# A change to a kernel

A Trainium2 kernel in raw Bass. Each change is traced through the code before it is run; then its result is given, and at the end why.

## The inputs

From the reference program:

~~~python
kernel_name = 'mk_xattn_ffn_d1_seqx_r4_3efd0d'
~~~

The reference program's inputs, by name, type and shape:

~~~text
x: float32 [8, 256, 256]
ctx_1024: float32 [8, 120, 256]
L0_xattn_Wq: float32 [256, 1024]
L0_xattn_bq: float32 [1024]
L0_xattn_Wk: float32 [256, 1024]
L0_xattn_bk: float32 [1024]
L0_xattn_Wv: float32 [256, 1024]
L0_xattn_bv: float32 [1024]
L0_xattn_Wo: float32 [1024, 256]
L0_xattn_bo: float32 [256]
L0_ffn_clip_x: float32 [1]
L0_ffn_clip_down: float32 [1]
L0_ffn_w_gate: float32 [704, 256]
L0_ffn_w_up: float32 [704, 256]
L0_ffn_w_down: float32 [256, 704]
~~~

## The kernel

This version passes the check below. Parts that the changes do not touch are left out, as marked.

~~~python
from contextlib import ExitStack
import concourse.bass as bass
from concourse import mybir
P = 128
B, SQ, DM = 8, 256, 256
SK = 120
H, D = 16, 64
I = 704
KT = DM // P
PAIRS = B // 2
SLOTS = H // 2
QT = SQ // P
TP = 2 * QT
PT = TP * P
NT = B * QT
IT = (I + P - 1) // P
ILAST = I - (IT - 1) * P
CH = NT // TP
WSCALE = 8.0
SOFTMAX_SCALE = D ** -0.5 / (WSCALE * WSCALE)
MASKED = -1.0e30
QMAX = 127.0
ROUND = 1.5 * 2.0 ** 23
EPS = 1e-5
WCHUNKS = 4
WC = H * D // WCHUNKS
OUT_LAG = 5
HALF = SLOTS // 2
def build(nc, x, ctx_in, Wq, bq, Wk, bk, Wv, bv, Wo, bo, clip_x, clip_down, w_gate, w_up, w_down, out):
    f32, f16, bf16 = mybir.dt.float32, mybir.dt.float16, mybir.dt.bfloat16
    ALU, ACT, X = mybir.AluOpType, mybir.ActivationFunctionType, mybir.AxisListType.X
    ds = bass.ds
    with ExitStack() as stack:
        def sem(name):
            return stack.enter_context(nc.semaphore(name))
        def sb(name, shape, dt, scope=stack):
            return scope.enter_context(nc.sbuf_tensor(name, shape, dt))
        x_sb = sb("x_sb", [P, NT, DM], f32)
        ident = sb("ident", [P, P], f32)
# ... lines 40 to 45 left out
        bq_sb = sb("bq_sb", [P, SLOTS], f32)
# ... lines 47 to 74 left out
        W16 = {n: [sb(f"{n}_{part}", [P, KT, H * D], f16, attn) for part in ("hi", "lo")] for n in ("Wq", "Wk", "Wv")}
        Wo_f = sb("Wo_f", [P, SLOTS, DM], f32, attn)
        Wo16 = [sb(f"Wo_{part}", [P, SLOTS, DM], f16, attn) for part in ("hi", "lo")]
        bv_wide = sb("bv_wide", [P, SLOTS, P], f32, attn)
        xh = sb("xh", [P, TP, DM], f32, attn)
        xT = [sb(f"xT_{part}", [P, KT, NT * P], f16, attn) for part in ("hi", "lo")]
# ... lines 81 to 91 left out
        oT = [sb(f"oT_{part}", [P, SLOTS, PT], f16, attn) for part in ("hi", "lo")]
        stage = ExitStack()
        Wstage = {n: sb(f"{n}_stage", [P, KT, H * D], f32, stage) for n in ("Wq", "Wk", "Wv")}
# ... lines 95 to 114 left out
        banks = [stack.enter_context(nc.psum_tensor(f"bank{n}", [P, 512], f32)) for n in range(8)]
# ... lines 116 to 118 left out
        A_bank = banks[6]
        C_bank = banks[7]
# ... lines 121 to 125 left out
        w_scaled, w_hi, wq_lo, wkv_lo, wo_hi, wo_lo = sem("w_scaled"), sem("w_hi"), sem("wq_lo"), sem("wkv_lo"), sem("wo_hi"), sem("wo_lo")
# ... lines 127 to 134 left out
        aux_done, aux_hi, aux_lo = sem("aux_done"), sem("aux_hi"), sem("aux_lo")
        q_done, q_hi, q_lo = sem("q_done"), sem("q_hi"), sem("q_lo")
        kv_done, kv_hi, kv_lo = sem("kv_done"), sem("kv_hi"), sem("kv_lo")
# ... lines 138 to 147 left out
        o_done = [sem("o_done0"), sem("o_done1")]
        ot_done, ot_hi, ot_lo = sem("ot_done"), sem("ot_hi"), sem("ot_lo")
        out_done, out_added = sem("out_done"), sem("out_added")
# ... lines 151 to 159 left out
        block = stack.enter_context(nc.Block())
        def exists(it, j, d):
            return not (is_first(it) and j + d < 0) and not (
                isinstance(it, int) and it == PAIRS - 1 and j + d >= SLOTS)
        def slot_no(it, j, d):
            return it * SLOTS + (j + d)
        def first(it, j, d, n=1):
            return is_first(it) and j + d < n
        def out_tile(it, j):
            n = j - OUT_LAG
            return it * SLOTS + n, n // SLOTS, n % TP, (n % SLOTS) // TP
        def has_out(it, j):
            n = j - OUT_LAG
            return not (isinstance(it, int) and it == 0 and n < 0) and not (
                isinstance(it, int) and it == PAIRS - 1 and n >= SLOTS)
        def has_next_pair(it):
            return not (isinstance(it, int) and it == PAIRS - 1)
        AUX_STEPS = {3: 0, 4: 1, 5: 2}
        WT_STEPS = {2: ("gate", 0), 3: ("gate", 1), 4: ("up", 0), 5: ("up", 1), 6: ("down", 0), 7: ("down", 1)}
        X_bank = banks[2]
        def is_last(it):
            return isinstance(it, int) and it == PAIRS - 1
        def is_first(it):
            return isinstance(it, int) and it == 0
        def finishes(it, j):
            _, off, t, half = out_tile(it, j)
            return (off, t) if has_out(it, j) and half == 1 else None
        def run_steps(eng, step):
            for j in range(-2, SLOTS):
                step(0, j)
            with eng.Fori(1, PAIRS - 1) as it:
                for j in range(SLOTS):
                    step(it, j)
            for j in range(SLOTS + OUT_LAG):
                step(PAIRS - 1, j)
        SECOND_LN = 5
        def is_pair0(pair):
            return isinstance(pair, int) and pair == 0
        def tile_of(tensor, row):
            return tensor[:, ds(row, 1), :].rearrange("p a d -> p (a d)")
        def n_q(it, j):
            return slot_no(it, j, 2) + 1
        def int_view(name):
            if name == "down":
                return w_int[name][:, :].rearrange("p (t n) -> p t n", t=KT)[:, :, 0:I]
            return w_int[name][:, :].rearrange("p (t n) -> p t n", t=IT)
        def xq_bank(g):
            return banks[4 + g % 2][:, :].bitcast(bf16)
        def h_half(g):
            return h[:, g // 2].rearrange("p i t -> p (i t)")[:, (g % 2) * (IT * PT // 2):(g % 2 + 1) * (IT * PT // 2)]
        @block.sync
        def _(sp):
# ... lines 212 to 229 left out
            with nc.sync.Fori(1, PAIRS) as pair:
                sp.wait_ge(aux_done, pair * 3)
                sp.dma_start(ctx_sb[:, :, :], ctx_v[:, ds(pair * 2, 2), :]).then_inc(ctx_in_s, 16)
            out_v = out.rearrange("b (t p) d -> p (b t) d", p=P)
            for t in range(NT // 2):
# ... lines 235 to 238 left out
        def _(pool):
            count = [0]
            def link(ins):
                count[0] += 1
                ins.then_inc(pool_chain, 1)
                pool.wait_ge(pool_chain, count[0])
# ... lines 245 to 256 left out
            def first_rstd(tiles, nth):
                pool.wait_ge(stats_done, nth)
                link(nc.gpsimd.tensor_scalar(xveps[:, tiles], xmv[:, tiles, 1], EPS, None, ALU.add))
                nc.gpsimd.tensor_tensor(xrstd[:, tiles], xveps[:, tiles], minus_half[:, tiles], ALU.pow).then_inc(rstd_done, 1)
            def second_rstd(pair):
                pool.wait_ge(mv_done, pair + 1)
                pool.sem_inc(pool_waited, 1)
                nc.gpsimd.tensor_scalar(veps[:, :], mv[:, :, 1], EPS, None, ALU.add).then_inc(veps_done, 1)
                pool.wait_ge(veps_done, pair + 1)
                nc.gpsimd.tensor_tensor(rstd[:, :], veps[:, :], minus_half[:, 0:TP], ALU.pow).then_inc(pool_rstd, 1)
            def add_bias(pair):
                pool.wait_ge(bo_done, 1)
                pool.wait_ge(ln_done, pair + 1)
                xs = x_sb[:, ds(pair * TP, TP), :]
                nc.gpsimd.tensor_tensor(xs, xs, bo_all[:, :].unsqueeze(1).broadcast_to((P, TP, DM)),
                                        ALU.add).then_inc(xb_done, 1)
            def weights_low(c):
                cols = slice(c * WC, (c + 1) * WC)
                for i, n in ((1, "Wk"), (2, "Wv")):
                    pool.wait_ge(w_hi, 3 * c + i + 1)
                    nc.gpsimd.tensor_tensor(W16[n][1][:, :, cols], Wstage[n][:, :, cols], W16[n][0][:, :, cols],
                                            ALU.subtract).then_inc(wkv_lo, 1)
            first_rstd(slice(0, TP), 1)
            weights_low(0)
            def step(it, j):
                if exists(it, j, 1):
                    n, ring = slot_no(it, j, 1), (j + 1) % 2
                    if first(it, j, 1):
                        pool.wait_ge(consts_done, 5)
                    for hd in range(2):
                        pool.wait_ge(exp_done[hd], n + 1)
                        if not first(it, j, 1, 2):
                            pool.wait_ge(t_done[hd], n - 1)
                        nc.gpsimd.tensor_tensor(prob16[:, ring, hd, 0], prob[:, ring, hd],
                                                ones[:, 0:SK].unsqueeze(1).broadcast_to((P, 4, SK)),
                                                ALU.mult).then_inc(split_hi[hd], 1)
                        pool.wait_ge(split_hi[hd], n + 1)
                        nc.gpsimd.tensor_tensor(prob16[:, ring, hd, 1], prob[:, ring, hd], prob16[:, ring, hd, 0],
                                                ALU.subtract).then_inc(split_lo[hd], 1)
                if is_first(it) and j == -1:
                    first_rstd(slice(TP, NT), 2)
                if is_first(it) and j in (-2, 0, 2):
                    weights_low(j // 2 + 2)
                if is_first(it) and j == 3:
                    add_bias(0)
                if has_next_pair(it) and j == 4:
                    add_bias(it + 1)
                if not is_first(it) and j == SECOND_LN:
                    second_rstd(it - 1)
                if is_last(it) and j in (0, 1, 2):
                    pool.wait_ge(wscale_done, 1)
                    w, at, tiles, width = ((wg_f, 0, IT, DM), (wu_f, IT, IT, DM), (wd_f, 2 * IT, KT, I))[j]
                    for i in range(tiles):
                        last = nc.gpsimd.tensor_scalar(w[:, i, 0:width], w[:, i, 0:width], wrecip[:, at + i:at + i + 1],
                                                       ROUND, ALU.mult, ALU.add)
                    last.then_inc(wround_done, 1)
# ... lines 313 to 323 left out
        def _(act):
            act.wait_ge(bias_in, 16 * 6)
            nc.scalar.activation(clip_exp[:, :], clips[:, :], ACT.Exp, scale=-1.0).then_inc(clip_exp_done, 1)
            def aux(n, what, pair, bank=X_bank):
                act.wait_ge(aux_done, n + 1)
                if what < 2:
                    nc.scalar.activation(xT[0][:, what, ds(pair * PT, PT)], bank[:, :], ACT.Copy).then_inc(aux_hi, 1)
                else:
                    nc.scalar.activation(cT[0][:, :, :], bank[:, 0:KT * 2 * SK].rearrange("p (t n) -> p t n", t=KT),
                                         ACT.Copy).then_inc(aux_hi, 1)
            def weights_hi(c):
                act.wait_ge(w_in[c], 48)
                cols = slice(c * WC, (c + 1) * WC)
                nc.scalar.activation(W16["Wq"][0][:, :, cols], Wstage["Wq"][:, :, cols], ACT.Copy,
                                     scale=WSCALE).then_inc(w_hi, 1)
                for i, n in ((1, "Wk"), (2, "Wv")):
                    nc.scalar.activation(Wstage[n][:, :, cols], Wstage[n][:, :, cols], ACT.Copy, scale=WSCALE).then_inc(w_scaled, 1)
                for i, n in ((1, "Wk"), (2, "Wv")):
                    act.wait_ge(w_scaled, 2 * c + i)
                    nc.scalar.activation(W16[n][0][:, :, cols], Wstage[n][:, :, cols], ACT.Copy).then_inc(w_hi, 1)
            for what in range(3):
                aux(what, what, 0, banks[2 + what])
            weights_hi(0)
            act.wait_ge(wo_in, 16)
            nc.scalar.activation(Wo16[0][:, :, :], Wo_f[:, :, :], ACT.Copy, scale=WSCALE).then_inc(wo_hi, 1)
            def exps(it, j, hd):
                n, ring = slot_no(it, j, 1), (j + 1) % 2
                act.wait_ge(bias_done[hd], n + 1)
                if not first(it, j, 1, 2):
                    act.wait_ge(split_lo[hd], n - 1)
                for u in range(4):
                    last = nc.scalar.activation(prob[:, ring, hd, u], S_bank[hd][:, u * SK:(u + 1) * SK], ACT.Exp,
                                                bias=exp_bias[:, ring, hd, u:u + 1], scale=SOFTMAX_SCALE)
                last.then_inc(exp_done[hd], 1)
            def step(it, j):
                if exists(it, j, -1):
                    m = slot_no(it, j, -1)
                    act.wait_ge(ot_done, m + 1)
                    nc.scalar.activation(oT[0][:, (j - 1) % SLOTS, :], A_bank[:, :], ACT.Copy).then_inc(ot_hi, 1)
                if has_next_pair(it) and (j - 1) in AUX_STEPS:
                    aux((it + 1) * 3 + AUX_STEPS[j - 1], AUX_STEPS[j - 1], it + 1)
                if exists(it, j, 2):
                    n, ring, slot = slot_no(it, j, 2), j % 2, (j + 2) % SLOTS
                    act.wait_ge(kv_done, n + 1)
                    if first(it, j, 2):
                        act.wait_ge(bias_scaled, 1)
                        act.wait_ge(consts_done, 5)
                    nc.scalar.activation(k[0][:, ring, :], C_bank[:, 0:2 * SK], ACT.Identity, bias=bk_sb[:, slot:slot + 1])
                    nc.scalar.activation(v[0][:, (slot // 2) % 2, slot % 2, :, 0:D],
                                         C_bank[0:SK, 2 * SK:2 * SK + WC].rearrange("p (a d) -> p a d", d=D),
                                         ACT.Copy).then_inc(kv_hi, 1)
                if exists(it, j, 1):
                    exps(it, j, 0)
                if exists(it, j, 0):
                    act.wait_ge(t_done[1], slot_no(it, j, 0) + 1)
                    nc.scalar.activation(probT[:, 1], T_bank[1][0:SK, :].rearrange("p (a u c) -> p a u c", a=2, u=4),
                                         ACT.Copy).then_inc(pT_done[1], 1)
                if exists(it, j, 2):
                    act.wait_ge(q_done, n_q(it, j))
                    nc.scalar.activation(q[0][:, j % 2, :], A_bank[:, :], ACT.Identity,
                                         bias=bq_sb[:, (j + 2) % SLOTS:(j + 2) % SLOTS + 1]).then_inc(q_hi, 1)
                if exists(it, j, 1):
                    exps(it, j, 1)
                if is_first(it) and j in (-2, 0, 2):
                    weights_hi(j // 2 + 2)
                if is_first(it) and j == -1:
                    act.wait_ge(bo_psum, 1)
                    nc.scalar.activation(bo_all[:, :], PV_bank[1][:, 0:DM], ACT.Copy).then_inc(bo_done, 1)
            run_steps(nc.scalar, step)
            act.wait_ge(scale_done, 1)
            for g in range(CH):
                xs = xh2[:, g * TP:(g + 1) * TP, :]
                nc.scalar.activation(xs, xs, ACT.Copy, bias=ROUND, scale=scales[:, 1:2]).then_inc(xr_done, 1)
            act.wait_ge(gscale_done, 1)
            for n in range(CH * IT):
                act.wait_ge(gate_done, n + 1)
                if n >= 2:
                    act.wait_ge(h_done, n - 1)
                nc.scalar.activation(sil[:, n % 2, :], banks[n % 2][:, :], ACT.Silu,
                                     scale=gscale[:, n % IT:n % IT + 1]).then_inc(sil_done, 1)
            act.wait_ge(scale_done, 2)
            for g in range(2 * CH):
                nc.scalar.activation(h_half(g), h_half(g), ACT.Copy, bias=ROUND, scale=scales[:, 3:4]).then_inc(hr_done, 1)
        @block.vector
        def _(dve):
            count = [0]
            def link(ins):
                count[0] += 1
                ins.then_inc(dve_chain, 1)
                dve.wait_ge(dve_chain, count[0])
            def first_stats(t0, t1):
                for t in range(t0, t1):
                    last = nc.vector.bn_stats(xstats[:, t], x_sb[:, t, :])
                link(last)
                for t in range(t0, t1):
                    last = nc.vector.bn_aggr(xmv[:, t], xstats[:, t])
                last.then_inc(stats_done, 1)
            def normalise(pair):
                if is_pair0(pair):
                    dve.wait_ge(rstd_done, 1)
                else:
                    dve.wait_ge(rstd_done, 2)
                    dve.wait_ge(aux_done, 3 * pair)
                for t in range(TP):
                    row = pair * TP + t
                    last = nc.vector.tensor_scalar(xh[:, t, :], tile_of(x_sb, row), tile_of(xmv, row)[:, 0:1],
                                                   xrstd[:, ds(row, 1)], ALU.subtract, ALU.mult)
                last.then_inc(ln_done, 1)
            def aux(n, what, pair, bank=X_bank):
                dve.wait_ge(aux_hi, n + 1)
                if what < 2:
                    nc.vector.tensor_tensor(xT[1][:, what, ds(pair * PT, PT)], bank[:, :],
                                            xT[0][:, what, ds(pair * PT, PT)], ALU.subtract).then_inc(aux_lo, 1)
                else:
                    nc.vector.tensor_tensor(cT[1][:, :, :], bank[:, 0:KT * 2 * SK].rearrange("p (t n) -> p t n", t=KT),
                                            cT[0][:, :, :], ALU.subtract).then_inc(aux_lo, 1)
            def wq_low(c):
                dve.wait_ge(w_hi, 3 * c + 1)
                cols = slice(c * WC, (c + 1) * WC)
                nc.vector.scalar_tensor_tensor(out=W16["Wq"][1][:, :, cols], in0=Wstage["Wq"][:, :, cols], scalar=WSCALE,
                                               in1=W16["Wq"][0][:, :, cols], op0=ALU.mult, op1=ALU.subtract).then_inc(wq_lo, 1)
            dve.wait_ge(x_in[0], 16)
            first_stats(0, TP)
# ... lines 447 to 450 left out
            dve.wait_ge(ident_done, 2)
            nc.vector.tensor_copy(ident16[:, :], ident[:, :]).then_inc(consts_done, 1)
            nc.vector.tensor_copy(identb[:, :], ident[:, :]).then_inc(consts_done, 1)
            for what in range(3):
                aux(what, what, 0, banks[2 + what])
# ... lines 456 to 463 left out
            last.then_inc(bv_wide_done, 1)
            def row_maxima(it, j, hd):
                n, ring = slot_no(it, j, 1), (j + 1) % 2
                dve.wait_ge(s_done[hd], n + 1)
                nc.vector.tensor_reduce(row_max[:, ring, hd], S_bank[hd][:, 0:4 * SK].rearrange("p (u k) -> p u k", u=4),
                                        X, ALU.max).then_inc(max_done[hd], 1)
                dve.wait_ge(max_done[hd], n + 1)
                nc.vector.tensor_scalar(exp_bias[:, ring, hd], row_max[:, ring, hd], -SOFTMAX_SCALE, None,
                                        ALU.mult).then_inc(bias_done[hd], 1)
            def divide(it, j, hd):
                n = slot_no(it, j, 0)
                pv = PV_bank[hd][:, 0:4 * (D + 1)].rearrange("p (u c) -> p u c", u=4)
                dve.wait_ge(pv_done[hd], n + 1)
                nc.vector.reciprocal(rden[:, hd], pv[:, :, D]).then_inc(rden_done[hd], 1)
                dve.wait_ge(rden_done[hd], n + 1)
                nc.vector.tensor_tensor(o[:, :, hd, :], pv[:, :, 0:D], rden[:, hd].unsqueeze(2).broadcast_to((P, 4, D)),
                                        ALU.mult).then_inc(o_done[hd], 1)
            def add_out(it, j):
                n, off, t, half = out_tile(it, j)
                dve.wait_ge(out_done, n + 1)
                if half == 0:
                    dve.wait_ge(xb_done, it + off + 1)
                else:
                    dve.wait_ge(out_added, n - TP + 1)
                row = tile_of(x_sb, (it + off) * TP + t)
                nc.vector.scalar_tensor_tensor(out=row, in0=C_bank[:, 0:DM], scalar=1.0 / WSCALE, in1=row,
                                               op0=ALU.mult, op1=ALU.add).then_inc(out_added, 1)
            def second_stats(it, off, t):
                dve.wait_ge(out_added, (it + off) * SLOTS + TP + t + 1)
                dve.sem_inc(dve_waited, 1)
                nc.vector.bn_stats(stats[:, t], tile_of(x_sb, (it + off) * TP + t)).then_inc(bn2_done, 1)
                if t == TP - 1:
                    dve.wait_ge(bn2_done, (it + off + 1) * TP)
                    dve.sem_inc(dve_waited, 1)
                    for i in range(TP):
                        last = nc.vector.bn_aggr(mv[:, i], stats[:, i])
                    last.then_inc(mv_done, 1)
            def second_normalise(pair):
                dve.wait_ge(pool_rstd, pair + 1)
                for t in range(TP):
                    row = pair * TP + t
                    last = nc.vector.tensor_scalar(tile_of(xh2, row), tile_of(x_sb, row), mv[:, t, 0:1], rstd[:, t:t + 1],
                                                   ALU.subtract, ALU.mult)
                last.then_inc(xh2_done, 1)
            def second_peak(pair):
                dve.wait_ge(xh2_done, pair + 1)
                nc.vector.tensor_reduce(xpeak[:, ds(pair, 1)], xh2[:, ds(pair * TP, TP), :].rearrange("p t d -> p (t d)"), X,
                                        ALU.max, apply_absolute_value=True).then_inc(xpeak_done, 1)
            def weight_work(it, j):
                if is_first(it) and j == 3:
                    dve.wait_ge(ffn_w_in, 16 * 5)
                    nc.vector.memset(wg_f[ILAST:P, IT - 1, :], 1.0).then_inc(pad_done, 1)
                    nc.vector.memset(wu_f[ILAST:P, IT - 1, :], 1.0).then_inc(pad_done, 1)
                    nc.vector.memset(wdT[ILAST:P, IT - 1, :], 0.0).then_inc(pad_done, 1)
                    dve.wait_ge(pad_done, 3)
                if is_first(it) and j in (3, 4, 5):
                    at, w = ((0, wg_f[:, :, :]), (IT, wu_f[:, :, :]), (2 * IT, wd_f[:, :, 0:I]))[j - 3]
                    tiles = KT if j == 5 else IT
                    nc.vector.tensor_reduce(wscale[:, at:at + tiles], w, X, ALU.max, apply_absolute_value=True).then_inc(wmax_done, 1)
                if is_first(it) and j == 6:
                    dve.wait_ge(wmax_done, 3)
                    link(nc.vector.tensor_scalar(wscale[:, :], wscale[:, :], 1.0 / QMAX, None, ALU.mult))
                    nc.vector.reciprocal(wrecip[:, :], wscale[:, :]).then_inc(wscale_done, 1)
                    for i in range(KT):
                        last = nc.vector.tensor_scalar(diag[:, i, :], ident[:, :], wscale[:, 2 * IT + i:2 * IT + i + 1], None, ALU.mult)
                    last.then_inc(diag_done, 1)
                    dve.wait_ge(clip_exp_done, 1)
                    link(nc.vector.tensor_scalar(clip_scale[:, :], clip_exp[:, :], 1.0, None, ALU.add))
                    link(nc.vector.reciprocal(clip_scale[:, :], clip_scale[:, :]))
                    link(nc.vector.tensor_scalar(clip_scale[:, :], clip_scale[:, :], 1.0 / QMAX, None, ALU.mult))
                if is_last(it) and j in (1, 2, 3):
                    dve.wait_ge(wround_done, j)
                    name, w = (("gate", wg_f[:, :, :]), ("up", wu_f[:, :, :]), ("down", wd_f[:, :, 0:I]))[j - 1]
                    nc.vector.tensor_scalar(int_view(name), w, ROUND, None, ALU.subtract).then_inc(wint_done, 1)
            def transposed_weight(it, j):
                if is_last(it) and (j - 1) in WT_STEPS:
                    name, kt = WT_STEPS[j - 1]
                    dve.wait_ge(wT_psum, j - min(WT_STEPS))
                    bank = X_bank[:, :].bitcast(bf16)
                    if name == "down":
                        nc.vector.tensor_copy(wdT[:, 0:IT - 1, kt * P:(kt + 1) * P],
                                              bank[:, 0:(IT - 1) * P].rearrange("p (i c) -> p i c", c=P))
                        nc.vector.tensor_copy(wdT[0:ILAST, IT - 1, kt * P:(kt + 1) * P],
                                              bank[0:ILAST, (IT - 1) * P:IT * P]).then_inc(wT_done, 1)
                    else:
                        dst = wgT if name == "gate" else wuT
                        nc.vector.memset(dst[:, kt, I:IT * P], 0.0)
                        nc.vector.tensor_copy(dst[:, kt, 0:I], bank[:, 0:I]).then_inc(wT_done, 1)
                if is_last(it) and j == max(WT_STEPS) + 2:
                    dve.wait_ge(wds_psum, 1)
                    nc.vector.tensor_copy(wd_scale_all[:, :], X_bank[:, 0:DM]).then_inc(wds_done, 1)
            def step(it, j):
                if exists(it, j, -1):
                    m = slot_no(it, j, -1)
                    dve.wait_ge(ot_hi, m + 1)
                    nc.vector.tensor_tensor(oT[1][:, (j - 1) % SLOTS, :], A_bank[:, :], oT[0][:, (j - 1) % SLOTS, :],
                                            ALU.subtract).then_inc(ot_lo, 1)
                if has_next_pair(it) and (j - 1) in AUX_STEPS:
                    aux((it + 1) * 3 + AUX_STEPS[j - 1], AUX_STEPS[j - 1], it + 1)
                transposed_weight(it, j)
                if exists(it, j, 2):
                    n, ring, slot = slot_no(it, j, 2), j % 2, (j + 2) % SLOTS
                    dve.wait_ge(kv_hi, n + 1)
                    nc.vector.scalar_tensor_tensor(out=k[1][:, ring, :], in0=C_bank[:, 0:2 * SK], scalar=bk_sb[:, slot:slot + 1],
                                                   in1=k[0][:, ring, :], op0=ALU.add, op1=ALU.subtract)
                    nc.vector.tensor_tensor(v[1][:, (slot // 2) % 2, slot % 2, :, 0:D],
                                            C_bank[0:SK, 2 * SK:2 * SK + WC].rearrange("p (a d) -> p a d", d=D),
                                            v[0][:, (slot // 2) % 2, slot % 2, :, 0:D], ALU.subtract).then_inc(kv_lo, 1)
                if exists(it, j, 1):
                    row_maxima(it, j, 0)
                    row_maxima(it, j, 1)
                if exists(it, j, 0):
                    dve.wait_ge(t_done[0], slot_no(it, j, 0) + 1)
                    nc.vector.tensor_copy(probT[:, 0], T_bank[0][0:SK, :].rearrange("p (a u c) -> p a u c", a=2, u=4))\
                        .then_inc(pT_done[0], 1)
                weight_work(it, j)
                if exists(it, j, 0) and not first(it, j, 0, 0):
                    divide(it, j, 0)
                if exists(it, j, 2):
                    dve.wait_ge(q_hi, n_q(it, j))
                    nc.vector.scalar_tensor_tensor(out=q[1][:, j % 2, :], in0=A_bank[:, :],
                                                   scalar=bq_sb[:, (j + 2) % SLOTS:(j + 2) % SLOTS + 1],
                                                   in1=q[0][:, j % 2, :], op0=ALU.add, op1=ALU.subtract).then_inc(q_lo, 1)
                if exists(it, j, 0):
                    divide(it, j, 1)
                if has_out(it, j):
                    add_out(it, j)
                if is_first(it) and j in (-2, 0, 2):
                    wq_low(j // 2 + 2)
                if is_first(it) and j == -2:
                    dve.wait_ge(wo_hi, 1)
                    nc.vector.scalar_tensor_tensor(out=Wo16[1][:, :, :], in0=Wo_f[:, :, :], scalar=WSCALE, in1=Wo16[0][:, :, :],
                                                   op0=ALU.mult, op1=ALU.subtract).then_inc(wo_lo, 1)
                    for p in range(1, PAIRS):
                        dve.wait_ge(x_in[p], 16)
                    first_stats(TP, NT)
                if has_next_pair(it) and j == 1:
                    normalise(it + 1)
                if finishes(it, j):
                    second_stats(it, *finishes(it, j))
                if not is_first(it) and j == SECOND_LN + 1:
                    second_normalise(it - 1)
                if not is_first(it) and j == SECOND_LN + 2:
                    second_peak(it - 1)
            run_steps(nc.vector, step)
            second_normalise(PAIRS - 1)
            second_peak(PAIRS - 1)
            dve.wait_ge(xpeak_done, PAIRS)
            nc.vector.tensor_reduce(peak[:, 0:1], xpeak[:, :], X, ALU.max).then_inc(peak_done, 1)
            def spread_scale(which):
                dve.wait_ge(peak_psum, which + 1)
                link(nc.vector.tensor_reduce(peak_row[:, 2 * which + 1:2 * which + 2], banks[7][0:1, 0:P], X, ALU.max))
                link(nc.vector.tensor_scalar(peak_row[:, 2 * which:2 * which + 1], peak_row[:, 2 * which + 1:2 * which + 2],
                                             clip_scale[:, which:which + 1], None, ALU.mult))
                nc.vector.reciprocal(peak_row[:, 2 * which + 1:2 * which + 2], peak_row[:, 2 * which:2 * which + 1])\
                    .then_inc(prow_done, 1)
                dve.wait_ge(scale_psum, which + 1)
                nc.vector.tensor_copy(scales[:, 2 * which:2 * which + 2], banks[7][:, 0:2]).then_inc(scale_done, 1)
# ... lines 622 to 624 left out
            for g in range(CH + 1):
                if g < CH:
                    dve.wait_ge(xc_done, g + 1)
                    nc.vector.tensor_scalar(xq[:, g * TP:(g + 1) * TP, :], xh2[:, g * TP:(g + 1) * TP, :], ROUND, None,
                                            ALU.subtract).then_inc(xq_done, 1)
                if g:
                    dve.wait_ge(xqT_psum, g)
                    nc.vector.tensor_copy(xqT[:, :, (g - 1) * PT:g * PT],
                                          xq_bank(g - 1).rearrange("p (t n) -> p t n", t=KT)).then_inc(xqT_done, 1)
            def smallest(n):
                dve.wait_ge(h_done, n + 1)
                nc.vector.tensor_reduce(lows[:, n:n + 1], h[:, n // IT, n % IT, :], X, ALU.min,
                                        negate=True).then_inc(low_done, 1)
# ... lines 638 to 652 left out
            def output(n):
                dve.wait_ge(down_done, n + 1)
                ys = y[:, 2 * n:2 * n + 2, :]
                nc.vector.scalar_tensor_tensor(out=ys, in0=banks[n % 4][:, :].rearrange("p (t d) -> p t d", t=2),
                                               scalar=scales[:, 2:3], in1=wd_scale_all[:, :].unsqueeze(1).broadcast_to((P, 2, DM)),
                                               op0=ALU.mult, op1=ALU.mult).then_inc(y_done, 1)
                dve.wait_ge(y_done, n + 1)
                nc.vector.tensor_tensor(ys, ys, x_sb[:, 2 * n:2 * n + 2, :], ALU.add).then_inc(res_done, 1)
            for g in range(2 * CH):
                dve.wait_ge(hc_done, g + 1)
                nc.vector.tensor_scalar(hq[:, g // 2].rearrange("p i t -> p (i t)")[:, (g % 2) * (IT * PT // 2):(g % 2 + 1) * (IT * PT // 2)],
                                        h_half(g), ROUND, None, ALU.subtract).then_inc(hq_done, 1)
                if g % 2 == 0 and g >= 2:
                    output(g - 2)
# ... lines 667 to 670 left out
        def _(pe):
            def three(out_ap, lhs, rhs, start, stop):
                passes = ((0, 0), (0, 1), (1, 0))
                for n, (a, b) in enumerate(passes):
                    last = nc.tensor.matmul(out_ap, lhs(a), rhs(b), start=start and n == 0, stop=stop and n == 2)
                return last
            def aux(n, what, pair, bank=X_bank):
                if what < 2:
                    pe.wait_ge(ln_done, pair + 1)
                    for t in range(TP):
                        last = nc.tensor.transpose(bank[:, t * P:(t + 1) * P], xh[:, t, what * P:(what + 1) * P], ident[:, :])
                else:
                    pe.wait_ge(ctx_in_s, (pair + 1) * 16)
                    for kt in range(KT):
                        for b in range(2):
                            at = (kt * 2 + b) * SK
                            last = nc.tensor.transpose(bank[:, at:at + SK], ctx_sb[:, b, kt * P:(kt + 1) * P],
                                                       ident[0:SK, 0:SK])
                last.then_inc(aux_done, 1)
            pe.wait_ge(ident_done, 2)
            for what in range(3):
                aux(what, what, 0, banks[2 + what])
            pe.wait_ge(bias_in, 16 * 6)
            nc.tensor.transpose(S_bank[1][:, 0:3 * SLOTS], bias_rows[:, :], ident[0:3 * SLOTS, 0:3 * SLOTS]).then_inc(bias_cols, 1)
            pe.wait_ge(aux_lo, 3)
            def step(it, j):
                if exists(it, j, -1):
                    m = slot_no(it, j, -1)
                    for hd in range(2):
                        pe.wait_ge(o_done[hd], m + 1)
                    pe.wait_ge(q_lo, slot_no(it, j, 1) + 1 if exists(it, j, 1) else PAIRS * SLOTS)
                    for t in range(TP):
                        b, qt = t // QT, t % QT
                        last = nc.tensor.transpose(A_bank[:, t * P:(t + 1) * P],
                                                   o[:, qt * 2 + b].rearrange("p h d -> p (h d)"), ident[:, :])
                    last.then_inc(ot_done, 1)
                if exists(it, j, 2):
                    n, slot, off = slot_no(it, j, 2), (j + 2) % SLOTS, (j + 2) // SLOTS
                    cols = slice(slot * P, (slot + 1) * P)
                    if is_first(it):
                        pe.wait_ge(wkv_lo, 2 * (slot // 2) + 2 if off == 0 else 2 * WCHUNKS)
                    if has_out(it, j - 1):
                        pe.wait_ge(out_added, out_tile(it, j - 1)[0] + 1)
                    elif not first(it, j, 2):
                        pe.wait_ge(kv_lo, n)
                    if off:
                        pe.wait_ge(aux_lo, (it + 2) * 3)
                    for kt in range(KT):
                        three(C_bank[:, 0:2 * SK], lambda a: W16["Wk"][a][:, kt, cols],
                              lambda a: cT[a][:, kt, :], kt == 0, kt == KT - 1)
                    b, vcols = slot % 2, slice((slot // 2) * WC, (slot // 2 + 1) * WC)
                    for kt in range(KT):
                        last = three(C_bank[0:SK, 2 * SK:2 * SK + WC], lambda a: cT[a][:, kt, b * SK:(b + 1) * SK],
                                     lambda a: W16["Wv"][a][:, kt, vcols], kt == 0, kt == KT - 1)
                    last.then_inc(kv_done, 1)
                if exists(it, j, 1):
                    n, ring = slot_no(it, j, 1), (j + 1) % 2
                    pe.wait_ge(q_lo, n + 1)
                    pe.wait_ge(kv_lo, n + 1)
                    if first(it, j, 1):
                        pe.wait_ge(consts_done, 5)
                    for hd in range(2):
# ... lines 733 to 743 left out
                        last.then_inc(s_done[hd], 1)
                if exists(it, j, 0):
                    n, ring = slot_no(it, j, 0), j % 2
                    for hd in range(2):
                        pe.wait_ge(split_lo[hd], n + 1)
                        if not first(it, j, 0):
                            pe.wait_ge(pT_done[hd], n)
                        if hd == 0 and has_next_pair(it) and (j - 1) in AUX_STEPS:
                            pe.wait_ge(aux_lo, (it + 1) * 3 + AUX_STEPS[j - 1] + 1)
                        if hd == 0 and is_last(it) and (j - 1) in WT_STEPS:
                            pe.wait_ge(wT_done, j - min(WT_STEPS))
                        for part in range(2):
                            for u in range(4):
                                at = (part * 4 + u) * P
                                last = nc.tensor.transpose(T_bank[hd][0:SK, at:at + P], prob16[:, ring, hd, part, u], ident16[:, :])
                        last.then_inc(t_done[hd], 1)
                if exists(it, j, 2):
                    n, slot, off = slot_no(it, j, 2), (j + 2) % SLOTS, (j + 2) // SLOTS
                    cols = slice(slot * P, (slot + 1) * P)
                    if is_first(it):
                        pe.wait_ge(wq_lo, slot // 2 + 1 if off == 0 else WCHUNKS)
                    if exists(it, j, -1):
                        pe.wait_ge(ot_lo, slot_no(it, j, -1) + 1)
                    elif not first(it, j, 2):
                        pe.wait_ge(q_lo, n)
                    for kt in range(KT):
                        last = three(A_bank[:, :], lambda a: W16["Wq"][a][:, kt, cols],
                                     lambda a: xT[a][:, kt, ds((it + off) * PT, PT)], kt == 0, kt == KT - 1)
                    last.then_inc(q_done, 1)
                if exists(it, j, 0):
                    n = slot_no(it, j, 0)
                    if first(it, j, 0):
                        pe.wait_ge(bo_done, 1)
                    if exists(it, j, 1):
                        pe.wait_ge(kv_lo, slot_no(it, j, 1) + 1)
                    for hd in range(2):
                        pe.wait_ge(pT_done[hd], n + 1)
                        if not first(it, j, 0):
                            pe.wait_ge(o_done[hd], n)
                        for u in range(4):
                            b, head = u % 2, 2 * (j % 2) + hd
                            at = u * (D + 1)
                            last = three(PV_bank[hd][:, at:at + D + 1], lambda a: probT[:, hd, a, u],
                                         lambda a: v[a][:, (j // 2) % 2, b, head, :], True, True)
                        last.then_inc(pv_done[hd], 1)
                if has_out(it, j):
                    n, _, t, half = out_tile(it, j)
                    pe.wait_ge(ot_lo, slot_no(it, j, -2) + 1 if exists(it, j, -2) else PAIRS * SLOTS)
                    if is_first(it) and j == OUT_LAG:
                        pe.wait_ge(wo_lo, 1)
                    if exists(it, j, 2):
                        pe.wait_ge(kv_lo, slot_no(it, j, 2) + 1)
                    else:
                        pe.wait_ge(out_added, n)
                    for i in range(HALF):
                        slot = half * HALF + i
                        last = three(C_bank[:, 0:DM], lambda a: oT[a][:, slot, t * P:(t + 1) * P],
                                     lambda a: Wo16[a][:, slot, :], i == 0, i == HALF - 1)
                    last.then_inc(out_done, 1)
                if is_first(it) and j == -2:
                    pe.wait_ge(bv_wide_done, 1)
                    pe.wait_ge(wo_in, 16)
                    for s in range(SLOTS):
                        nc.tensor.matmul(PV_bank[1][:, 0:DM], bv_wide[:, s, :], Wo_f[:, s, :], start=s == 0, stop=False)
                    nc.tensor.matmul(PV_bank[1][:, 0:DM], ones[0:1, :], bo_row[:, :], start=False, stop=True).then_inc(bo_psum, 1)
                if has_next_pair(it) and j in AUX_STEPS:
                    pe.wait_ge(pT_done[0], slot_no(it, j, 0) + 1)
                    aux((it + 1) * 3 + AUX_STEPS[j], AUX_STEPS[j], it + 1)
                if is_last(it) and j in WT_STEPS:
                    name, kt = WT_STEPS[j]
                    pe.wait_ge(wint_done, ("gate", "up", "down").index(name) + 1)
                    pe.wait_ge(pT_done[0], slot_no(it, j, 0) + 1)
                    bank = X_bank[:, :].bitcast(bf16)
                    for i in range(IT):
# ... lines 818 to 827 left out
            def spread_scale(which):
                pe.wait_ge(peak_done, which + 1)
                nc.tensor.transpose(banks[7][0:1, 0:P], peak[:, which:which + 1], ident[:, :]).then_inc(peak_psum, 1)
                pe.wait_ge(prow_done, which + 1)
                nc.tensor.matmul(banks[7][:, 0:2], ones[0:1, :], peak_row[:, 2 * which:2 * which + 2],
                                 start=True, stop=True).then_inc(scale_psum, 1)
# ... lines 834 to 866 left out
_INS = ['x', 'ctx_1024', 'L0_xattn_Wq', 'L0_xattn_bq', 'L0_xattn_Wk', 'L0_xattn_bk', 'L0_xattn_Wv', 'L0_xattn_bv',
        'L0_xattn_Wo', 'L0_xattn_bo', 'L0_ffn_clip_x', 'L0_ffn_clip_down', 'L0_ffn_w_gate', 'L0_ffn_w_up', 'L0_ffn_w_down']
def kernel(**inputs):
# ... lines 870 to 875 left out
    for name in _INS:
        a = np.ascontiguousarray(inputs[name])
        arrays[f"in_{name}"] = a
        args.append(nc.dram_tensor(f"in_{name}", a.shape, mb.dt.from_np(a.dtype), kind="ExternalInput").ap())
    out = nc.dram_tensor("out", (B, SQ, DM), mb.dt.float32, kind="ExternalOutput").ap()
# ... lines 881 to 884 left out
~~~

## The check

Each version is built for the chip and then run in the instruction-level simulator with its race detector on. The run must end, and the outputs must be finite and agree with the reference within bounds. A version can fail by a data race, a semaphore race, a deadlock, NaN or inf, wrong values, a read of memory that it has not written, or a refusal by the build. The simulator fills memory that was never written with NaN and refuses most reads of bytes that still belong to an earlier tile.

## Change 1, to the kernel above

~~~diff
--- before.py
+++ after.py
@@ -174,7 +174,7 @@
                 isinstance(it, int) and it == PAIRS - 1 and n >= SLOTS)
         def has_next_pair(it):
             return not (isinstance(it, int) and it == PAIRS - 1)
-        AUX_STEPS = {3: 0, 4: 1, 5: 2}
+        AUX_STEPS = {2: 0, 3: 1, 4: 2}
         WT_STEPS = {2: ("gate", 0), 3: ("gate", 1), 4: ("up", 0), 5: ("up", 1), 6: ("down", 0), 7: ("down", 1)}
         X_bank = banks[2]
         def is_last(it):
@@ -356,10 +356,6 @@
                                                 bias=exp_bias[:, ring, hd, u:u + 1], scale=SOFTMAX_SCALE)
                 last.then_inc(exp_done[hd], 1)
             def step(it, j):
-                if exists(it, j, -1):
-                    m = slot_no(it, j, -1)
-                    act.wait_ge(ot_done, m + 1)
-                    nc.scalar.activation(oT[0][:, (j - 1) % SLOTS, :], A_bank[:, :], ACT.Copy).then_inc(ot_hi, 1)
                 if has_next_pair(it) and (j - 1) in AUX_STEPS:
                     aux((it + 1) * 3 + AUX_STEPS[j - 1], AUX_STEPS[j - 1], it + 1)
                 if exists(it, j, 2):
@@ -378,12 +374,16 @@
                     act.wait_ge(t_done[1], slot_no(it, j, 0) + 1)
                     nc.scalar.activation(probT[:, 1], T_bank[1][0:SK, :].rearrange("p (a u c) -> p a u c", a=2, u=4),
                                          ACT.Copy).then_inc(pT_done[1], 1)
+                if exists(it, j, -1):
+                    m = slot_no(it, j, -1)
+                    act.wait_ge(ot_done, m + 1)
+                    nc.scalar.activation(oT[0][:, (j - 1) % SLOTS, :], A_bank[:, :], ACT.Copy).then_inc(ot_hi, 1)
+                if exists(it, j, 1):
+                    exps(it, j, 1)
                 if exists(it, j, 2):
                     act.wait_ge(q_done, n_q(it, j))
                     nc.scalar.activation(q[0][:, j % 2, :], A_bank[:, :], ACT.Identity,
                                          bias=bq_sb[:, (j + 2) % SLOTS:(j + 2) % SLOTS + 1]).then_inc(q_hi, 1)
-                if exists(it, j, 1):
-                    exps(it, j, 1)
                 if is_first(it) and j in (-2, 0, 2):
                     weights_hi(j // 2 + 2)
                 if is_first(it) and j == -1:
@@ -553,14 +553,11 @@
                     dve.wait_ge(wds_psum, 1)
                     nc.vector.tensor_copy(wd_scale_all[:, :], X_bank[:, 0:DM]).then_inc(wds_done, 1)
             def step(it, j):
-                if exists(it, j, -1):
-                    m = slot_no(it, j, -1)
-                    dve.wait_ge(ot_hi, m + 1)
-                    nc.vector.tensor_tensor(oT[1][:, (j - 1) % SLOTS, :], A_bank[:, :], oT[0][:, (j - 1) % SLOTS, :],
-                                            ALU.subtract).then_inc(ot_lo, 1)
                 if has_next_pair(it) and (j - 1) in AUX_STEPS:
                     aux((it + 1) * 3 + AUX_STEPS[j - 1], AUX_STEPS[j - 1], it + 1)
                 transposed_weight(it, j)
+                if exists(it, j, 1):
+                    row_maxima(it, j, 0)
                 if exists(it, j, 2):
                     n, ring, slot = slot_no(it, j, 2), j % 2, (j + 2) % SLOTS
                     dve.wait_ge(kv_hi, n + 1)
@@ -570,24 +567,22 @@
                                             C_bank[0:SK, 2 * SK:2 * SK + WC].rearrange("p (a d) -> p a d", d=D),
                                             v[0][:, (slot // 2) % 2, slot % 2, :, 0:D], ALU.subtract).then_inc(kv_lo, 1)
                 if exists(it, j, 1):
-                    row_maxima(it, j, 0)
                     row_maxima(it, j, 1)
                 if exists(it, j, 0):
                     dve.wait_ge(t_done[0], slot_no(it, j, 0) + 1)
                     nc.vector.tensor_copy(probT[:, 0], T_bank[0][0:SK, :].rearrange("p (a u c) -> p a u c", a=2, u=4))\
                         .then_inc(pT_done[0], 1)
-                weight_work(it, j)
-                if exists(it, j, 0) and not first(it, j, 0, 0):
-                    divide(it, j, 0)
-                if exists(it, j, 2):
-                    dve.wait_ge(q_hi, n_q(it, j))
-                    nc.vector.scalar_tensor_tensor(out=q[1][:, j % 2, :], in0=A_bank[:, :],
-                                                   scalar=bq_sb[:, (j + 2) % SLOTS:(j + 2) % SLOTS + 1],
-                                                   in1=q[0][:, j % 2, :], op0=ALU.add, op1=ALU.subtract).then_inc(q_lo, 1)
-                if exists(it, j, 0):
-                    divide(it, j, 1)
+                if exists(it, j, -1):
+                    m = slot_no(it, j, -1)
+                    dve.wait_ge(ot_hi, m + 1)
+                    nc.vector.tensor_tensor(oT[1][:, (j - 1) % SLOTS, :], A_bank[:, :], oT[0][:, (j - 1) % SLOTS, :],
+                                            ALU.subtract).then_inc(ot_lo, 1)
                 if has_out(it, j):
                     add_out(it, j)
+                if exists(it, j, 0):
+                    divide(it, j, 0)
+                    divide(it, j, 1)
+                weight_work(it, j)
                 if is_first(it) and j in (-2, 0, 2):
                     wq_low(j // 2 + 2)
                 if is_first(it) and j == -2:
@@ -605,6 +600,11 @@
                     second_normalise(it - 1)
                 if not is_first(it) and j == SECOND_LN + 2:
                     second_peak(it - 1)
+                if exists(it, j, 2):
+                    dve.wait_ge(q_hi, n_q(it, j))
+                    nc.vector.scalar_tensor_tensor(out=q[1][:, j % 2, :], in0=A_bank[:, :],
+                                                   scalar=bq_sb[:, (j + 2) % SLOTS:(j + 2) % SLOTS + 1],
+                                                   in1=q[0][:, j % 2, :], op0=ALU.add, op1=ALU.subtract).then_inc(q_lo, 1)
             run_steps(nc.vector, step)
             second_normalise(PAIRS - 1)
             second_peak(PAIRS - 1)
@@ -694,16 +694,6 @@
             nc.tensor.transpose(S_bank[1][:, 0:3 * SLOTS], bias_rows[:, :], ident[0:3 * SLOTS, 0:3 * SLOTS]).then_inc(bias_cols, 1)
             pe.wait_ge(aux_lo, 3)
             def step(it, j):
-                if exists(it, j, -1):
-                    m = slot_no(it, j, -1)
-                    for hd in range(2):
-                        pe.wait_ge(o_done[hd], m + 1)
-                    pe.wait_ge(q_lo, slot_no(it, j, 1) + 1 if exists(it, j, 1) else PAIRS * SLOTS)
-                    for t in range(TP):
-                        b, qt = t // QT, t % QT
-                        last = nc.tensor.transpose(A_bank[:, t * P:(t + 1) * P],
-                                                   o[:, qt * 2 + b].rearrange("p h d -> p (h d)"), ident[:, :])
-                    last.then_inc(ot_done, 1)
                 if exists(it, j, 2):
                     n, slot, off = slot_no(it, j, 2), (j + 2) % SLOTS, (j + 2) // SLOTS
                     cols = slice(slot * P, (slot + 1) * P)
@@ -757,19 +747,30 @@
                                 at = (part * 4 + u) * P
                                 last = nc.tensor.transpose(T_bank[hd][0:SK, at:at + P], prob16[:, ring, hd, part, u], ident16[:, :])
                         last.then_inc(t_done[hd], 1)
-                if exists(it, j, 2):
-                    n, slot, off = slot_no(it, j, 2), (j + 2) % SLOTS, (j + 2) // SLOTS
-                    cols = slice(slot * P, (slot + 1) * P)
-                    if is_first(it):
-                        pe.wait_ge(wq_lo, slot // 2 + 1 if off == 0 else WCHUNKS)
-                    if exists(it, j, -1):
-                        pe.wait_ge(ot_lo, slot_no(it, j, -1) + 1)
-                    elif not first(it, j, 2):
-                        pe.wait_ge(q_lo, n)
-                    for kt in range(KT):
-                        last = three(A_bank[:, :], lambda a: W16["Wq"][a][:, kt, cols],
-                                     lambda a: xT[a][:, kt, ds((it + off) * PT, PT)], kt == 0, kt == KT - 1)
-                    last.then_inc(q_done, 1)
+                if exists(it, j, -1):
+                    m = slot_no(it, j, -1)
+                    for hd in range(2):
+                        pe.wait_ge(o_done[hd], m + 1)
+                    pe.wait_ge(q_lo, slot_no(it, j, 1) + 1 if exists(it, j, 1) else PAIRS * SLOTS)
+                    for t in range(TP):
+                        b, qt = t // QT, t % QT
+                        last = nc.tensor.transpose(A_bank[:, t * P:(t + 1) * P],
+                                                   o[:, qt * 2 + b].rearrange("p h d -> p (h d)"), ident[:, :])
+                    last.then_inc(ot_done, 1)
+                if has_out(it, j):
+                    n, _, t, half = out_tile(it, j)
+                    pe.wait_ge(ot_lo, slot_no(it, j, -2) + 1 if exists(it, j, -2) else PAIRS * SLOTS)
+                    if is_first(it) and j == OUT_LAG:
+                        pe.wait_ge(wo_lo, 1)
+                    if exists(it, j, 2):
+                        pe.wait_ge(kv_lo, slot_no(it, j, 2) + 1)
+                    else:
+                        pe.wait_ge(out_added, n)
+                    for i in range(HALF):
+                        slot = half * HALF + i
+                        last = three(C_bank[:, 0:DM], lambda a: oT[a][:, slot, t * P:(t + 1) * P],
+                                     lambda a: Wo16[a][:, slot, :], i == 0, i == HALF - 1)
+                    last.then_inc(out_done, 1)
                 if exists(it, j, 0):
                     n = slot_no(it, j, 0)
                     if first(it, j, 0):
@@ -786,20 +787,19 @@
                             last = three(PV_bank[hd][:, at:at + D + 1], lambda a: probT[:, hd, a, u],
                                          lambda a: v[a][:, (j // 2) % 2, b, head, :], True, True)
                         last.then_inc(pv_done[hd], 1)
-                if has_out(it, j):
-                    n, _, t, half = out_tile(it, j)
-                    pe.wait_ge(ot_lo, slot_no(it, j, -2) + 1 if exists(it, j, -2) else PAIRS * SLOTS)
-                    if is_first(it) and j == OUT_LAG:
-                        pe.wait_ge(wo_lo, 1)
-                    if exists(it, j, 2):
-                        pe.wait_ge(kv_lo, slot_no(it, j, 2) + 1)
-                    else:
-                        pe.wait_ge(out_added, n)
-                    for i in range(HALF):
-                        slot = half * HALF + i
-                        last = three(C_bank[:, 0:DM], lambda a: oT[a][:, slot, t * P:(t + 1) * P],
-                                     lambda a: Wo16[a][:, slot, :], i == 0, i == HALF - 1)
-                    last.then_inc(out_done, 1)
+                if exists(it, j, 2):
+                    n, slot, off = slot_no(it, j, 2), (j + 2) % SLOTS, (j + 2) // SLOTS
+                    cols = slice(slot * P, (slot + 1) * P)
+                    if is_first(it):
+                        pe.wait_ge(wq_lo, slot // 2 + 1 if off == 0 else WCHUNKS)
+                    if exists(it, j, -1):
+                        pe.wait_ge(ot_lo, slot_no(it, j, -1) + 1)
+                    elif not first(it, j, 2):
+                        pe.wait_ge(q_lo, n)
+                    for kt in range(KT):
+                        last = three(A_bank[:, :], lambda a: W16["Wq"][a][:, kt, cols],
+                                     lambda a: xT[a][:, kt, ds((it + off) * PT, PT)], kt == 0, kt == KT - 1)
+                    last.then_inc(q_done, 1)
                 if is_first(it) and j == -2:
                     pe.wait_ge(bv_wide_done, 1)
                     pe.wait_ge(wo_in, 16)
~~~

### Trace

1. Hunks in order.
- `AUX_STEPS` goes from {3,4,5} to {2,3,4}: when the next pair's xT and cT are made, through `X_bank` = banks[2], with aux_done, aux_hi, aux_lo.
- ACT step: the oT[0] copy (A_bank, ot_hi) moves after probT; exps(…,1) moves before q[0].
- DVE step: row_maxima 0 goes before kv_lo; the oT[1] subtract and add_out go after probT; both divides and weight_work follow.
- DVE step: the q[1] subtract (q_lo) goes to the end of the step.
- PE step: the o transposes (A_bank, ot_done) move after T; the out product (C_bank) goes before PV; the q product (A_bank, q_done) goes after PV.

2. A_bank ownership. PE order in step j is: o transposes of slot j-1, out, PV, q of slot j+2. Do the transposes overwrite unread q? They keep `pe.wait_ge(q_lo, slot_no(it, j, 1) + 1 …)`; for it=0, j=1 that is q_lo ≥ 3, the last act of DVE step 0. The q product waits `ot_lo, slot_no(it, j, -1) + 1`, i.e. 1 at j=1, after both oT readers. In the last pair, j=7 has no slot j+1, so the wait is 32, met at j=5. Closed.

3. Cycle through DVE's new order, step j=1. row_maxima 0 needs S of slot 2. PE gives it after KV of slot 3 (needs kv_lo 3, from step 0) and after q_lo 3. The S matmul lines are left out, so no other wait there is assumed. DVE kv_lo for slot 3 needs kv_hi, which ACT gives before exps 0. row_maxima 1 precedes ot_lo, while ACT needs ot_done, given by PE after T. T needs split_lo of slot 1, from Pool's previous step. None of these waits for a later item of its own chain. Closed.

4. First trip, j=-2. The q product needs wq_lo ≥ 1; the preamble lines that would raise it are left out. DVE now runs wq_low(1) before q_lo 1. It needs w_hi ≥ 4 from weights_hi(1), which ACT issues after q_hi and so after PE's q product. DVE then waits q_hi 1, already reachable. No cycle from this move.

5. C_bank. The out product waits kv_lo of slot j+2, and KV of the next step waits `out_added, out_tile(it, j - 1)[0] + 1`. At j=5, n=0, add_out waits out_done 1. Moving it before PV leaves both waits in place. o is rewritten by divide only after pv_done, and PV follows the o transposes on PE. Closed.

6. xT and xh under the earlier aux. normalise(it+1) runs at j=1, and aux 0 at PE j=2 waits `ln_done, pair + 1`. xT is addressed by `ds(pair * PT, PT)`, a separate region per pair. banks[2]: at j=3, T waits aux_lo for step 2, and the aux transposes wait pT_done[0]. Closed.

7. cT under the earlier aux. It is written whole, as `cT[0][:, :, :]` and `cT[1][:, :, :]`, with no pair index. Who still reads the old pair? KV in step j serves slot j+2, and slot 7 is served at j=5, off = 0. Before the change, the context transpose came at the end of PE step 5, after those reads. The Trainium skill's TensorE page states that matmuls start and complete in program order, so aux_done then implied that KV of slot 7 had finished.

8. The same with {4: 2}, it=0. PE at the end of step 4 transposes ctx of pair 1 and raises aux_done to 6. ACT at the top of step 5 runs aux(5, 2, 1): `act.wait_ge(aux_done, n + 1)` = 6, then writes cT[0]. PE in step 5 issues KV of slot 7, reading `cT[a][:, kt, :]` for pair 0. Does a wait order them? PE waits kv_lo ≥ 7 (slot 6, step 4); `off` is 0, so no aux_lo wait. ACT's kv_done ≥ 8 wait comes after its aux. DVE's cT[1] write waits only aux_hi 6. So neither the reads precede the writes by a wait nor the reverse.

9. A middle trip, it=1. KV at j=5 also waits out_added for tile 7 (j-1=4), raised in DVE step 4, still before the cT writes. The overlap stands for pairs 0, 1 and 2; the last pair has no next one. The same overlap can also put pair it+1's context under pair it's slot 7, so finite wrong values are a consequence too.

10. WT steps in the last pair: PE at j=2 waits wint_done 1, from weight_work at j=1; DVE copies at j=3. Unaffected.

11. Weighing: the reordering of A_bank and C_bank holds. The earlier cT rewrite has no ordering against PE's reads for slot 7, on every schedule, first at pair 0, j=5. The race detector is expected to report it before output values are compared.

Verdict before the run: it fails with a data race (chance of passing: 3 in 100).

### Result

The version failed with a data race.

~~~text
RaceCondition: Single-core race (core 0)
WRITE(cT_hi) without proper synchronization with prior op READ(cT_hi) which is PE instruction #535, but this WRITE is only synchronized with PE instructions through #532.
Prior Instruction I-3173 :  PE Matmult out=[dt.float32@bank7_set:[[512, 128], [1, 240]]] in=[dt.float16@cT_hi_set:[[480, 128], [1, 240]], dt.float16@Wk_lo_set+896:[[2048, 128], [1, 128]]] start_tensor_calc=False stop_tensor_calc=False tile_size=(128, 128) tile_position=(0, 0) 
Current Instruction I-668 : ACT Activation wait:S[aux_done]>=6 out=[dt.float16@cT_hi_set:[[480, 128], [1, 480]]] in=[dt.float32@bank2_set:[[512, 128], [1, 480]], 0, 1, 0] func=ActivationFunctionType.Copy  update:S[aux_hi]++1
~~~

## Trying a fix

Steps 7 and 8 found it: I-668 is the ACT write to `cT[0]` after `aux_done` 6; I-3173, PE #535, is the slot-7 K product (`Wk_lo` +896), past #532. The context transpose must again follow step 5's KV; xT's earlier steps hold.

~~~diff
--- before.py
+++ after.py
@@ -175,5 +175,5 @@
         def has_next_pair(it):
             return not (isinstance(it, int) and it == PAIRS - 1)
-        AUX_STEPS = {2: 0, 3: 1, 4: 2}
+        AUX_STEPS = {2: 0, 3: 1, 5: 2}
         WT_STEPS = {2: ("gate", 0), 3: ("gate", 1), 4: ("up", 0), 5: ("up", 1), 6: ("down", 0), 7: ("down", 1)}
         X_bank = banks[2]
~~~

aux_done 6 now follows slot 7's K and V products in PE order, so both cT writes follow those reads; KV of slot 8 still waits aux_lo 6. The gap at key 4 leaves bank 2 to T in step 5, and T in step 6 waits for the context aux. No count changes. The remaining risk is a second fault in the reordered A_bank, C_bank or left-out S lines, which the first race could have hidden. Chance of passing: 88 in 100.

The patched version passed the check.

The run confirms that the context refill was the fault; the reordering passed with it, in the simulator and not on a chip. The patch cures it and gives up the context's earlier transpose. The cause's "must again follow" is false for the transpose: only the `cT` writes have to follow slot 7's reads, and a `kv_done` 8 wait before ACT's write would also order them. That T in step 5 uses bank 2 rests on left-out lines.

## Why change 1 failed

The deciding rule comes from the code: cT has no pair index, so its rewrite has to follow the last KV reads of the old pair, those of slot 7. What protected them before was PE's own order: the context transpose stood after those products, so its aux_done count covered them too.

A chip could be harmed as well. The Trainium skill's big-picture page says that engines run in parallel and synchronize only through semaphores, so slot 7 could read the next pair's context (not run).

The trace in hindsight. The forecast before the first run was right, and steps 7 and 8 decided it. One detail of step 9 is false: in a middle trip the out_added wait does not come on top of the kv_lo wait but replaces it, since `pe.wait_ge(kv_lo, n)` stands under the `elif`. The overlap that step 9 draws from it stands, because neither wait orders the slot 7 reads against the cT writes. Step 8's second exposure, DVE's cT[1] write behind only aux_hi 6, is gone in the patched version, since aux_hi 6 comes after aux_done 6 and that again follows slot 7's products on PE. The pass also bears out, in the simulator only, the reordering of A_bank and C_bank and the wq_low order at j=-2. Step 3 set aside the left-out S matmul lines, step 4 the preamble's wq_lo, and step 6 took T_bank's placement from unprinted lines. Step 9's wrong values are not run.

To carry over. When the refill of a buffer without a pair index is moved to an earlier pipeline step, find the old contents' last reader and, where that is a compute instruction on another engine, check that a wait before the write, on the writing engine, covers that reader, for instance through its own semaphore, through the increment of a later compute instruction or an explicit drain of the same in-order engine, or through a chain of such waits over other engines, as aux_hi carries aux_done to DVE's cT[1] write here.
